# A change to a kernel

A Trainium2 kernel in Tile for eight cores. Each change is traced through the code before it is run; then its result is given, and at the end why.

## The reference

~~~python
import numpy as np
import jax
import jax.numpy as jnp
def _softmax(x, axis=-1):
    return jax.nn.softmax(x, axis=axis)
def _gelu(x):
    return jax.nn.gelu(x, approximate=True)
def _silu(x):
    return jax.nn.silu(x)
def _sigmoid(x):
    return jax.nn.sigmoid(x)
def _layernorm(x, axis=-1, eps=1e-5):
    m = jnp.mean(x, axis=axis, keepdims=True)
    v = jnp.var(x, axis=axis, keepdims=True)
    return (x - m) / jnp.sqrt(v + eps)
def _scatter_add(tgt, idx, src, axis=0):
    return tgt.at[idx].add(src)
def _segment_sum(src, seg, n):
    return jax.ops.segment_sum(src, seg, n)
kernel_name = 'mk_conv_seq_d2_conv_nchw256_8c8d96'
def setup_float32(seed: int = 0):
    np.random.seed(seed)
    _w = jnp.asarray
    def _rec_inputs():
        import jax
        import jax.numpy as jnp
        _gk = jax.random.key(0)
        x = -0.0002928 + 1 * jax.random.normal(jax.random.fold_in(_gk, 1), (4, 256, 64, 64), jnp.float32)
        return x
    x = _rec_inputs()
    def _L0_conv_setup():
        import jax, jax.numpy as jnp
        import numpy as np
        from jax import lax
        B, C, H, W = (4, 256, 64, 64)
        DN = ('NCHW', 'OIHW', 'NCHW')
        key = jax.random.key(0)
        k1, k2, k3, k4, k5 = jax.random.split(key, 5)
        x = jax.random.normal(k1, (B, C, H, W), dtype=jnp.float32)
        w1 = jax.random.normal(k2, (128, C, 7, 7), dtype=jnp.float32) * 0.02
        b1 = jax.random.normal(k3, (128,), dtype=jnp.float32) * 0.02
        w2 = jax.random.normal(k4, (49, 128, 1, 1), dtype=jnp.float32) * 0.02
        b2 = jax.random.normal(k5, (49,), dtype=jnp.float32) * 0.02
        return {'x': x, 'w1': w1, 'b1': b1, 'w2': w2, 'b2': b2}
    _L0_conv_all = _L0_conv_setup()
    _L0_conv_in = {k: v for k, v in _L0_conv_all.items() if k in ('w1', 'b1', 'w2', 'b2', )}
    del _L0_conv_all
    def _L1_conv_setup():
        import jax, jax.numpy as jnp
        import numpy as np
        EPS = 1e-05
        def _conv(x, w, stride=1, pad=0):
            return jax.lax.conv_general_dilated(x, w, window_strides=(stride, stride), padding=[(pad, pad), (pad, pad)], dimension_numbers=('NCHW', 'OIHW', 'NCHW'))
        def _bn_train(x, gamma, beta):
            mean = x.mean(axis=(0, 2, 3), keepdims=True)
            var = x.var(axis=(0, 2, 3), keepdims=True)
            xn = (x - mean) * jax.lax.rsqrt(var + EPS)
            return gamma[None, :, None, None] * xn + beta[None, :, None, None]
        key = jax.random.key(0)
        ks = jax.random.split(key, 4)
        N, Cin, H, W = (32, 256, 56, 56)
        mid = 64
        return {'x': jax.random.normal(ks[0], (N, Cin, H, W), jnp.float32), 'w1': jax.random.normal(ks[1], (mid, Cin, 1, 1), jnp.float32), 'g1': jnp.ones((mid,), jnp.float32), 'b1': jnp.zeros((mid,), jnp.float32), 'w2': jax.random.normal(ks[2], (mid, mid, 3, 3), jnp.float32), 'g2': jnp.ones((mid,), jnp.float32), 'b2': jnp.zeros((mid,), jnp.float32), 'w3': jax.random.normal(ks[3], (4 * mid, mid, 1, 1), jnp.float32), 'g3': jnp.ones((4 * mid,), jnp.float32), 'b3': jnp.zeros((4 * mid,), jnp.float32)}
    _L1_conv_all = _L1_conv_setup()
    _L1_conv_in = {k: v for k, v in _L1_conv_all.items() if k in ('w1', 'g1', 'b1', 'w2', 'g2', 'b2', 'w3', 'g3', 'b3', )}
    del _L1_conv_all
    return {
        "x": x,
        "L0_conv_w1": _L0_conv_in["w1"],
        "L0_conv_b1": _L0_conv_in["b1"],
        "L0_conv_w2": _L0_conv_in["w2"],
        "L0_conv_b2": _L0_conv_in["b2"],
        "L1_conv_w1": _L1_conv_in["w1"],
        "L1_conv_g1": _L1_conv_in["g1"],
        "L1_conv_b1": _L1_conv_in["b1"],
        "L1_conv_w2": _L1_conv_in["w2"],
        "L1_conv_g2": _L1_conv_in["g2"],
        "L1_conv_b2": _L1_conv_in["b2"],
        "L1_conv_w3": _L1_conv_in["w3"],
        "L1_conv_g3": _L1_conv_in["g3"],
        "L1_conv_b3": _L1_conv_in["b3"],
    }
def reference_float32(x, L0_conv_w1, L0_conv_b1, L0_conv_w2, L0_conv_b2, L1_conv_w1, L1_conv_g1, L1_conv_b1, L1_conv_w2, L1_conv_g2, L1_conv_b2, L1_conv_w3, L1_conv_g3, L1_conv_b3):
    import jax
    import jax.numpy as jnp
    def _L0_conv_ref(x, w1, b1, w2, b2):
        import jax, jax.numpy as jnp
        import numpy as np
        from jax import lax
        B, C, H, W = (4, 256, 64, 64)
        DN = ('NCHW', 'OIHW', 'NCHW')
        k = lax.conv_general_dilated(x, w1, window_strides=(1, 1), padding=[(6, 6), (6, 6)], rhs_dilation=(2, 2), dimension_numbers=DN) + b1[None, :, None, None]
        k = lax.conv_general_dilated(k, w2, window_strides=(1, 1), padding=[(0, 0), (0, 0)], dimension_numbers=DN) + b2[None, :, None, None]
        attn = jax.nn.softmax(k, axis=1)
        xp = jnp.pad(x, ((0, 0), (0, 0), (6, 6), (6, 6)))
        shifts = jnp.stack([xp[:, :, 2 * u:2 * u + x.shape[2], 2 * v:2 * v + x.shape[3]] for u in range(7) for v in range(7)], axis=1)
        return jnp.einsum('bkchw,bkhw->bchw', shifts, attn)
    def _L1_conv_ref(x, w1, g1, b1, w2, g2, b2, w3, g3, b3):
        import jax, jax.numpy as jnp
        import numpy as np
        EPS = 1e-05
        def _conv(x, w, stride=1, pad=0):
            return jax.lax.conv_general_dilated(x, w, window_strides=(stride, stride), padding=[(pad, pad), (pad, pad)], dimension_numbers=('NCHW', 'OIHW', 'NCHW'))
        def _bn_train(x, gamma, beta):
            mean = x.mean(axis=(0, 2, 3), keepdims=True)
            var = x.var(axis=(0, 2, 3), keepdims=True)
            xn = (x - mean) * jax.lax.rsqrt(var + EPS)
            return gamma[None, :, None, None] * xn + beta[None, :, None, None]
        residual = x
        h = jax.nn.relu(_bn_train(_conv(x, w1, 1, 0), g1, b1))
        h = jax.nn.relu(_bn_train(_conv(h, w2, 1, 1), g2, b2))
        h = _bn_train(_conv(h, w3, 1, 0), g3, b3)
        return jax.nn.relu(h + residual)
    def _gn(v, G=32, eps=1e-5):
        B_, C_, H_, W_ = v.shape
        g = v.reshape(B_, G, C_ // G, H_, W_)
        m = jnp.mean(g, axis=(2, 3, 4), keepdims=True)
        s = jnp.var(g, axis=(2, 3, 4), keepdims=True)
        return ((g - m) / jnp.sqrt(s + eps)).reshape(v.shape)
    def _ln_c(v, eps=1e-6):
        m = jnp.mean(v, axis=1, keepdims=True)
        s = jnp.var(v, axis=1, keepdims=True)
        return (v - m) / jnp.sqrt(s + eps)
    def _ln_t(v, eps=1e-5):
        m = jnp.mean(v, axis=-1, keepdims=True)
        s = jnp.var(v, axis=-1, keepdims=True)
        return (v - m) / jnp.sqrt(s + eps)
    def _to_tokens(v):
        B_, C_, H_, W_ = v.shape
        return v.reshape(B_, C_, H_ * W_).transpose(0, 2, 1)
    def _from_tokens(t, like):
        B_, C_, H_, W_ = like.shape
        return t.transpose(0, 2, 1).reshape(B_, C_, H_, W_)
    x = _L0_conv_ref(x, L0_conv_w1, L0_conv_b1, L0_conv_w2, L0_conv_b2)
    x = _L1_conv_ref(x, L1_conv_w1, L1_conv_g1, L1_conv_b1, L1_conv_w2, L1_conv_g2, L1_conv_b2, L1_conv_w3, L1_conv_g3, L1_conv_b3)
    return x
_drawn_inputs = setup_float32
def setup_float32(seed=0):
    import zlib
    import numpy as np
    out = dict(_drawn_inputs(seed))
    spreads = {'L1_conv_g1': (1.0, 0.2),
     'L1_conv_b1': (0.0, 0.1),
     'L1_conv_g2': (1.0, 0.2),
     'L1_conv_b2': (0.0, 0.1),
     'L1_conv_g3': (1.0, 0.2),
     'L1_conv_b3': (0.0, 0.1)}
    factors = {'L0_conv_b1': 8.0}
    for name, (base, spread) in spreads.items():
        noise = np.random.default_rng([zlib.crc32(name.encode()), seed]).standard_normal(out[name].shape)
        drawn = base * np.exp(spread * noise) if base else spread * noise
        out[name] = jnp.asarray(drawn.astype(out[name].dtype))
    for name, factor in factors.items():
        out[name] = (out[name] * factor).astype(out[name].dtype)
    return out
def setup_inputs():
    return {k: jnp.asarray(v).astype(jnp.bfloat16) for k, v in setup_float32(0).items()}
def reference(**inputs):
    out = reference_float32(**{k: v.astype(jnp.float32) for k, v in inputs.items()})
    return jax.tree.map(lambda v: v.astype(jnp.bfloat16), out)
~~~

## The kernel

This version passes the check below. Parts that the changes do not touch are left out, as marked.

~~~python
from contextlib import ExitStack
import ml_dtypes
import numpy as np
from concourse import bass, mybir
from concourse.kernels.custom_comms.operand import get_peer_info
from concourse.libnrt import ArmIdentity
BF = mybir.dt.bfloat16
F32 = mybir.dt.float32
ALU = mybir.AluOpType
ACT = mybir.ActivationFunctionType
ET = mybir.EngineType
AX = mybir.AxisListType
EPS = 1e-5
PAIRS = [((1, 1), (1, 2)), ((2, 1), (2, 2)), ((1, 3), (2, 3)), ((3, 1), (3, 2)), ((3, 3),)]
NT = {1: 4, 2: 4, 3: 3}
# ... lines 16 to 24 left out
def _consts():
    bf = ml_dtypes.bfloat16
    ident = np.eye(128, dtype=np.float32)
    zsel = np.zeros((128, 8, 15, 32), np.float32)
    for u in range(7):
        for v in range(7):
            for s in range(8):
                for wi in range(32):
                    if (wi - s + 3) % 8 == v:
                        zsel[u * 7 + v, s, u + 4, wi] = 1
    mask = np.zeros((128, 2, 16), np.float32)
    for q in range(128):
        for fw in range(2):
            for wl in range(16):
                mask[q, fw, wl] = abs(q % 32 - (2 * wl + fw)) <= 3
# ... lines 40 to 43 left out
        fold[64 + k, BOT, k] = 1
    cb = np.concatenate([ident, mask.reshape(128, 32), fold.reshape(128, 147)], 1).astype(bf)
    f2 = np.tile(np.eye(64, dtype=np.float32), (2, 2))
    selp = np.zeros((128, 3), np.float32)
    for r in range(8):
        selp[2 * r, 0], selp[2 * r, 1], selp[2 * r + 1, 2] = 1 / 16, -1 / 16, 1 / 16
    sel3 = np.zeros((128, 6), np.float32)
    for r in range(8):
        for m in range(2):
            sel3[4 * r + 2 * m, m] = 1 / 8
            sel3[4 * r + 2 * m, 2 + m] = -1 / 8
            sel3[4 * r + 2 * m + 1, 4 + m] = 1 / 8
    cf = np.concatenate([ident, f2, selp, sel3], 1).astype(np.float32)
# ... lines 57 to 63 stand in the diff
    es = ExitStack()
    cb_np, cf_np, z_np, hm_np = _consts()
    cb_d = nc.inline_tensor(cb_np, name="cbf")
    cf_d = nc.inline_tensor(cf_np, name="cf32")
    z_d = nc.inline_tensor(z_np, name="zsel")
    hm_d = nc.inline_tensor(hm_np, name="hmask")
    by_logical = {ArmIdentity(k, n=128).logical: ArmIdentity(k, n=128) for k in range(128)}
    pid = nc.partition_id()
    half = pid % 2
    pp = es.enter_context(tc.sbuf_pool(name="persist", bufs=1))
    R = [pp.tile([128, 8, 1024], BF, name=f"recv{k}") for k in range(4)]
    ev = [pp.tile([16 if i < 2 else 32, 128], F32, name=f"every{i}") for i in range(3)]
    halo = pp.tile([128, 64], F32, name="halo")
    cc = es.enter_context(
        tc.collective(
            replica_groups=[list(range(8))],
            shared_outs=[t[:] for t in (*R, *ev, halo)],
            sems=8,
        )
    )
# ... lines 84 to 90 stand in the diff
    fold = cb[:, 160:307].rearrange("p (a b) -> p a b", a=3)
    identf, foldf, selp, sel3 = cf[:, 0:128], cf[:, 128:256], cf[:, 256:259], cf[:, 259:265]
    xT = pp.tile([128, 4, 6, 256], BF, name="xT")
    w2T = pp.tile([128, 64], BF, name="w2T")
    w2Tp = pp.tile([128, 128], BF, name="w2Tp")
# ... lines 96 to 101 stand in the diff
    dp = es.enter_context(tc.sbuf_pool(name="dpool", bufs=1))
    ps = es.enter_context(tc.psum_pool(name="ps", bufs=1))
    psB = es.enter_context(tc.psum_pool(name="psB", bufs=3))
    def bank(name, dt=F32):
        return psB.tile([128, 512 if dt == F32 else 1024], dt, name=name, tag="b")
    acc = [ps.tile([128, 512], F32, name=f"acc{k}", tag=f"acc{k}") for k in range(5)]
    early_cm = tc.sbuf_pool(name="early", bufs=1)
    ep = early_cm.__enter__()
# ... lines 110 to 194 stand in the diff
        g32 = wp.tile([128, 3, 3, 64], BF, name="G32")
        g22 = wp.tile([128, 3, 3, 64], BF, name="G22")
        for mu in range(4):
            nc.vector.tensor_tensor(g12[:, mu], wv[:, 2 * mu, 0:6:2], wv[:, 2 * mu, 1:6:2], ALU.add)
        for mu in range(3):
            nc.vector.tensor_tensor(wu2[:, mu], wv[:, 2 * mu], wv[:, 2 * mu + 1], ALU.add)
        for mu in range(3):
            nc.vector.tensor_tensor(g22[:, mu], wu2[:, mu, 0:6:2], wu2[:, mu, 1:6:2], ALU.add)
        for mu in range(3):
            nc.vector.tensor_tensor(
                g32[:, mu], wv[:, 2 * mu + 1, 0:6:2], wv[:, 2 * mu + 1, 1:6:2], ALU.add
            )
        def g(a, b, mu, mv):
            if a == 2:
                if mu == 3:
                    return g(1, b, 3, mv)
                if b == 2:
                    return g22[:, mu, mv] if mv < 3 else wu2[:, mu, 6]
                return wu2[:, mu, 2 * mv + (b == 3)]
            u = 2 * mu + (a == 3)
            if b == 2:
                if mv == 3:
                    return wv[:, u, 6]
                return (g12 if a == 1 else g32)[:, mu, mv]
            return wv[:, u, 2 * mv + (b == 3)]
        W[m] = g
    D = {}
    def transform(m):
        xm = xr[:, m].rearrange("p (i f) w -> p i f w", f=4)
        nc.scalar.copy(ra[1][:, :, :, 6:70], xm[:, :, 2:4, :])
        nc.vector.tensor_tensor(ra[0][:, :, :, 6:70], xm[:, :, 0:2, :], xm[:, :, 2:4, :], ALU.subtract)
# ... lines 226 to 233 stand in the diff
            dst = d[:, 0:n].rearrange("p i (h w) j -> p (i h) w j", h=2)
            def tap(off, src=src, cnt=19):
                return src[:, :, off % 4 : off % 4 + 2, off // 4 : off // 4 + cnt]
            if b == 2:
                nc.scalar.copy(dst, tap(2))
            elif b == 1:
                nc.vector.tensor_tensor(dst, tap(0), tap(2), ALU.subtract)
            else:
                nc.vector.tensor_tensor(dst[:, :, :, 0:18], tap(4, cnt=18), tap(2, cnt=18), ALU.subtract)
            D[a, b] = d
    def make_xT(m):
        xm = xr[:, m].rearrange("p (r h) (w f) -> p r h f w", h=2, f=2)
        xcv = xc[:].rearrange("p (h f) r w -> p h f r w", h=2)
        for h in range(2):
            nc.gpsimd.tensor_copy(
                xcv[:, h, :, 1:23, :].rearrange("p f r w -> p r f w"), xm[:, :, h, :, :]
            )
        for c in range(4):
            b = bank("pxT", BF)
            for k in range(6):
                nc.tensor.transpose(
                    b[:, k * 128 : k * 128 + 128],
                    xc[:, c, 4 * k : 4 * k + 4, :].rearrange("p r w -> p (r w)"),
                    ident,
                )
            dst = xT[:, c, :, m * 128 : m * 128 + 128]
            src = b[:, 0:768].rearrange("p (k c) -> p k c", k=6)
            if c % 2:
# ... lines 262 to 277 stand in the diff
            seq = []
            for i in range(max(len(s0), len(s1))):
                seq += s0[i : i + 1] + s1[i : i + 1]
        else:
            s = [(pr[0], mu, mv) for mu in range(3) for mv in range(3)]
            seq = [(i % 2, p, mu, mv) for i, (p, mu, mv) in enumerate(s)]
# ... lines 284 to 289 stand in the diff
                D[a, b][:, mu : mu + 8, :, mv : mv + 16],
                start=(m == 0 and h not in seen),
                stop=(m == 1 and i == last[h]),
# ... lines 293 to 305 stand in the diff
        nc.tensor.transpose(pw1[:, m * 64 : m * 64 + 64], w1c[:, m * 128 : m * 128 + 128], ident[0:64, 0:64])
    nc.scalar.copy(w1cT[:].rearrange("p m o -> p (m o)"), pw1[:, 0:128])
    w2d = ep.tile([64, 9, 2, 64], BF, name="w2d")
    for h in range(2):
        nc.gpsimd.tensor_copy(w2d[:, :, h, :], w2c[:].rearrange("o i t -> o t i"))
    pw2 = bank("pw2c", BF)
    for t in range(9):
        nc.tensor.transpose(
            pw2[:, t * 64 : t * 64 + 64], w2d[:, t].rearrange("o h i -> o (h i)"), ident[0:64, 0:64]
        )
    tv = pw2[:, 0:576].rearrange("p (y x o) -> p y x o", y=3, x=3)
    nc.vector.tensor_copy(WB[0:64, 0, :, 0:64], tv[0:64, 1])
    nc.vector.tensor_copy(WB[0:64, 0, :, 64:128], tv[0:64, 0])
    nc.vector.tensor_copy(WB[0:64, 1, :, 64:128], tv[0:64, 2])
    nc.vector.tensor_copy(WB[64:128, 0, :, 0:64], tv[64:128, 0])
    nc.vector.tensor_copy(WB[64:128, 1, :, 0:64], tv[64:128, 2])
    nc.vector.tensor_copy(WB[64:128, 1, :, 64:128], tv[64:128, 1])
    w3d = ep.tile([128, 2, 2, 64], BF, name="w3d")
    for h in range(2):
        nc.gpsimd.tensor_copy(w3d[:, :, h, :], w3c[:])
    pw3 = bank("pw3c", BF)
    for m in range(2):
        nc.tensor.transpose(
# ... lines 329 to 340 stand in the diff
        if k == 1:
            nc.scalar.activation(p[:], acc[k][:], ACT.Identity, bias=bcol[:])
# ... lines 343 to 349 stand in the diff
            for i, (k, f) in enumerate(lst):
                nc.tensor.matmul(
                    L[:, t * 49 : t * 49 + 49],
                    P[k][:, t * 128 : t * 128 + 128],
                    fold[:, f],
                    start=(t == 0 and i == 0),
                    stop=(i == len(lst) - 1),
                    skip_group_check=True,
                )
        Lv = L[:, 0:196].rearrange("p (t k) -> p t k", t=4)
        mx = lp.tile([128, 4], F32, name="mx", bufs=2)
        nc.vector.reduce_max(mx[:], Lv, axis=AX.X)
        e = lp.tile([128, 4, 49], F32, name="e", bufs=2)
        nc.vector.tensor_tensor(e[:], Lv, mx[:].unsqueeze(2).to_broadcast([128, 4, 49]), ALU.subtract)
        nc.scalar.activation(e[:], e[:], ACT.Exp)
        sm = lp.tile([128, 4], F32, name="sm", bufs=2)
        nc.vector.tensor_reduce(sm[:], e[:], axis=AX.X, op=ALU.add)
# ... lines 367 to 372 stand in the diff
        aT = lp.tile([49, 8, 4, 16], BF, name="aT", bufs=2)
        nc.scalar.copy(aT[:].rearrange("p a b c -> p (a b c)"), pt[0:49, 0:512])
        for b in range(3):
            rhs_ok = [rh for rh in range(2) if (2 * rh + fh, b) not in ((0, 2), (3, 0))]
            G = bank("G")
            Gv = G[:].rearrange("p (r t c j s) -> p r t c j s", r=2, t=4, c=4, j=4)
            av = aT[:].rearrange("p (t r) c (j s) -> p r t c s j", r=2, s=4)
            for rh in rhs_ok:
                r = 2 * rh + fh
                for s4 in range(4):
                    s = 2 * s4 + fw
                    ri = 4 * (b - 1) - r + 7
                    nc.tensor.matmul(
                        Gv[:, rh, :, :, :, s4],
                        zs[0:49, s, ri : ri + 4, :].rearrange("p a b -> p (a b)"),
                        av[:, rh, :, :, s4, :],
                        start=True,
                        stop=True,
                        skip_group_check=True,
                    )
            r0, r1 = rhs_ok[0], rhs_ok[-1] + 1
            n = (r1 - r0) * 16
            nc.vector.tensor_tensor(
                A[fh][:, b, r0:r1].rearrange("p r t c (w f) -> p f (r t c) w", f=2)[:, fw],
                G[:, r0 * 256 : r1 * 256].rearrange("p (g w) -> p g w", w=16),
# ... lines 398 to 407 stand in the diff
                bv = b[:].rearrange("p (t r h w f) -> p t h f r w", t=2, r=2, h=2, f=2)
                first = True
                for t2 in range(2):
                    t = tp * 2 + t2
                    for c in range(4):
                        for db in (1, 0, 2):
                            rs = slice(0, 2)
                            if (fh, db) == (0, 2):
                                rs = slice(1, 2)
                            if (fh, db) == (1, 0):
                                rs = slice(0, 1)
                            nc.tensor.matmul(
                                bv[:, t2, c // 2, c % 2, rs, :],
                                xT[:, c, t + db, m * 128 : m * 128 + 128],
                                A[fh][:, db, rs, t, c, :],
                                start=first,
                                stop=(db == 2),
                                skip_group_check=True,
                            )
                            first = False
                dst = Y[:, m].rearrange("p (g f) w -> p g (f w)", f=4)[
                    :, 4 * tp : 4 * tp + 4, 128 * fh : 128 * fh + 128
                ]
                src = b[:].rearrange("p (g w) -> p g w", g=4)
                if tp == 0:
# ... lines 433 to 462 stand in the diff
        pr = bank(f"prow{i}")
        nc.tensor.matmul(pr[0:ncol, 0:128], st[:, 0:ncol], fold_m, start=True, stop=True)
        row = small(ncol, 128, f"row{i}")
        nc.vector.tensor_copy(row[:], pr[0:ncol, 0:128])
        inc = cc.remote_dma_broadcast_einops(
            ev[i][:], row[:], remote_sem=sem_st[i], repeat="R s f -> S (R s) f"
        )
        return inc
    def bn_local(i, tiles):
        bs = lp.tile([128, len(tiles), 6], F32, name=f"bs{i}")
        for j, t in enumerate(tiles):
            nc.vector.bn_stats(bs[:, j], t)
        st = small(128, 2, f"st{i}")
        nc.vector.bn_aggr(st[:], bs[:].rearrange("p a b -> p (a b)"))
        nc.vector.scalar_tensor_tensor(st[:, 1:2], st[:, 0:1], st[:, 0:1], st[:, 1:2], ALU.mult, ALU.add)
        return st
    def bn_affine(i):
        pg = bank(f"pg{i}")
        nc.tensor.matmul(pg[:, 0:3], ev[i][:], selp[0:16, :], start=True, stop=True)
        v = small(128, 1, f"v{i}")
        sc = small(128, 1, f"sc{i}")
        bi = small(128, 1, f"bi{i}")
        nc.vector.tensor_scalar(v[:], pg[:, 1:2], pg[:, 0:1], pg[:, 2:3], ALU.mult, ALU.add)
        nc.vector.tensor_scalar(v[:], v[:], 0.0, EPS, ALU.max, ALU.add)
        nc.vector.reciprocal(v[:], v[:])
        nc.scalar.sqrt(v[:], v[:])
        nc.vector.tensor_tensor(sc[:], v[:], gb[:, 2 * i : 2 * i + 1], ALU.mult)
# ... lines 490 to 498 stand in the diff
        info = get_peer_info(arm.pa, peer.pa)
        cc.remote_dma(
            halo[:],
            edge[:],
            remote_sem=sem_halo,
            pid=info.peer_pid,
            routing_id=info.peer_routing_id,
            dma_engine_mask=info.peer_dma_mask,
        )
    cc.wait_inc(sem_st[0], inc0, acquire=[ev[0][:]])
    cc.wait_inc(sem_halo, 16, acquire=[halo[:]])
    sc, bi = bn_affine(0)
# ... lines 511 to 534 stand in the diff
        n = 0
        for bl in range(2):
            for dx in range(3):
                nc.tensor.matmul(
                    c2[:],
                    WB[:, bl, dx, :],
                    S[:, 8 * jh + bl : 8 * jh + bl + 8, dx : dx + 64],
                    start=(n == 0),
                    stop=(n == 5),
                )
                n += 1
        C2.append(c2)
    st = bn_local(1, [c[:] for c in C2])
    inc1 = stats_exchange(1, st, 2, foldf)
# ... lines 549 to 583 stand in the diff
    nc.tensor.matmul(pg[:, 0:6], ev[2][:], sel3[0:32, :], start=True, stop=True)
    g3 = small(128, 6, "g3")
    nc.vector.tensor_copy(g3[:], pg[:, 0:6])
    v3 = small(128, 2, "v3")
    sc3 = small(128, 2, "sc3")
    bi3 = small(128, 2, "bi3")
    nc.vector.tensor_tensor(v3[:], g3[:, 0:2], g3[:, 2:4], ALU.mult)
    nc.vector.tensor_tensor(v3[:], v3[:], g3[:, 4:6], ALU.add)
    nc.vector.tensor_scalar(v3[:], v3[:], 0.0, EPS, ALU.max, ALU.add)
    nc.vector.reciprocal(v3[:], v3[:])
    nc.scalar.sqrt(v3[:], v3[:])
# ... lines 595 to 630 stand in the diff
                    for i in range(1, 8)
                )
                cc.wait_inc(sem_r[k], n, acquire=[R[k][:]])
# ... lines 634 to 647 stand in the diff
                    dma_engine_mask=info.peer_dma_mask,
                )
    es.close()
~~~

## The check

Each version is built for the chip and then run in the instruction-level simulator with its race detector on. The run must end, and the outputs must be finite and agree with the reference within bounds. A version can fail by a data race, a semaphore race, a deadlock, NaN or inf, wrong values, a read of memory that it has not written, or a refusal by the build. The simulator fills memory that was never written with NaN and refuses most reads of bytes that still belong to an earlier tile. Tile gives a tile its slot at its first write; tiles of one tag take their slots in the order in which the code first writes them, while other ready work may be reordered; a deadlock over slots is found when the kernel is built.

## Change 1, to the kernel above

~~~diff
--- before.py
+++ after.py
@@ -57,7 +57,7 @@
     hm = np.zeros((2, 128), np.float32)
     hm[0, :64] = 1
     hm[1, 64:] = 1
-    return cb, cf, zsel.reshape(128, -1).astype(bf), hm
+    return cb, cf, zsel[:49].reshape(49, -1).astype(bf), hm
 def kernel(tc, ins, outs):
     nc = tc.nc
     out = outs[0]
@@ -84,7 +84,7 @@
     sem_st, sem_halo, sem_r = cc.sems[0:3], cc.sems[3], cc.sems[4:8]
     cb = pp.tile([128, 128 + 32 + 147], BF, name="cb")
     cf = pp.tile([128, 256 + 9], F32, name="cf")
-    zs = pp.tile([128, 8, 15, 32], BF, name="zs")
+    zs = pp.tile([49, 8, 15, 32], BF, name="zs")
     hmask = pp.tile([128, 1], F32, name="hmask_t")
     ident = cb[:, 0:128]
     mask = cb[:, 128:160].rearrange("p (a b) -> p a b", a=2)
@@ -96,6 +96,7 @@
     bcol = pp.tile([128, 1], F32, name="bcol")
     w1cT = pp.tile([128, 2, 64], BF, name="w1cT")
     w3T = pp.tile([128, 256], BF, name="w3T")
+    w3z = pp.tile([128, 2, 256], BF, name="w3z")
     WB = pp.tile([128, 2, 3, 128], BF, name="WB")
     gb = pp.tile([128, 8], F32, name="gb")
     wp = es.enter_context(tc.sbuf_pool(name="wpool", bufs=2))
@@ -110,85 +111,91 @@
     xr = ep.tile([128, 2, 44, 64], BF, name="xr")
     ra = [ep.tile([128, 11, 2, 76], BF, name=f"ra{a}") for a in range(3)]
     xc = ep.tile([128, 4, 24, 32], BF, name="xc")
+    for h in range(2):
+        nc.vector.memset(xr[:, :, 38 * h : 38 * h + 6, :], 0.0)
     for t in ra:
-        nc.gpsimd.memset(t[:], 0.0)
-    nc.vector.memset(xr[:, 0], 0.0)
-    nc.vector.memset(xr[:, 1], 0.0)
-    nc.gpsimd.memset(xc[:], 0.0)
+        nc.gpsimd.memset(t[:, :, :, 0:6], 0.0)
+        nc.gpsimd.memset(t[:, :, :, 70:76], 0.0)
+    for r in (0, 23):
+        nc.gpsimd.memset(xc[:, :, r, :], 0.0)
     x = ins["x"]
     def load_x(m):
-        cs = slice(m * 128, m * 128 + 128)
-        nc.sync.dma_start(out=xr[:, m, 6:38, :], in_=x[0, cs, bass.ds(half * 32, 32), :])
         nc.sync.dma_start(
-            out=xr[:, m, bass.ds(38 - 38 * half, 6), :], in_=x[0, cs, bass.ds(32 - 6 * half, 6), :]
+            out=xr[:, m, bass.ds(6 - 6 * half, 38), :],
+            in_=x[0, m * 128 : m * 128 + 128, bass.ds(half * 26, 38), :],
         )
     w1d = ins["L0_conv_w1"]
-    def load_w1(m):
-        t = ep.tile([128, 128, 49], BF, name="w1raw", bufs=2)
+    w1t = [ep.tile([128, 128, 49], BF, name="w1raw", bufs=2) for _ in range(2)]
+    def load_w1(m, c0, c1):
         nc.sync.dma_start(
-            out=t[:].rearrange("o c t -> o (c t)"),
-            in_=w1d[:, m * 128 : m * 128 + 128].rearrange("o c u v -> o (c u v)"),
-        )
-        return t
+            out=w1t[m][:, c0:c1].rearrange("o c t -> o (c t)"),
+            in_=w1d[:, m * 128 + c0 : m * 128 + c1].rearrange("o c u v -> o (c u v)"),
+        )
     w2raw = ep.tile([49, 128], BF, name="w2raw")
     b1c = ep.tile([128, 1], BF, name="b1c")
     b2c = ep.tile([128, 1], BF, name="b2c")
-    nc.vector.memset(b2c[:], 0.0)
     nc.vector.memset(w2T[:], 0.0)
     nc.vector.memset(w2Tp[:], 0.0)
-    nc.vector.memset(WB[:], 0.0)
+    nc.vector.memset(b2c[:], 0.0)
+    load_w1(0, 0, 64)
     nc.scalar.dma_start(out=cb[:], in_=cb_d[:, :])
     nc.scalar.dma_start(out=w2raw[:], in_=ins["L0_conv_w2"].rearrange("k o a b -> k (o a b)"))
     load_x(0)
-    w1t = [load_w1(0)]
-    nc.scalar.dma_start(out=b1c[:], in_=ins["L0_conv_b1"].rearrange("(o a) -> o a", a=1))
-    nc.scalar.dma_start(out=b2c[64:113, :], in_=ins["L0_conv_b2"].rearrange("(o a) -> o a", a=1))
+    load_w1(0, 64, 128)
     load_x(1)
-    w1t.append(load_w1(1))
+    load_w1(1, 0, 128)
+    nc.sync.dma_start(out=b1c[:], in_=ins["L0_conv_b1"].rearrange("(o a) -> o a", a=1))
+    nc.sync.dma_start(out=b2c[64:113, :], in_=ins["L0_conv_b2"].rearrange("(o a) -> o a", a=1))
     nc.sync.dma_start(out=zs[:].rearrange("p a b c -> p (a b c)"), in_=z_d[:, :])
     nc.sync.dma_start(out=cf[:], in_=cf_d[:, :])
     nc.sync.dma_start(out=hmask[:], in_=hm_d[bass.ds(half, 1), :].rearrange("a p -> p a"))
+    w1c = ep.tile([64, 256], BF, name="w1c")
+    nc.sync.dma_start(out=w1c[:], in_=ins["L1_conv_w1"].rearrange("o c a b -> o (c a b)"))
+    w2c = ep.tile([64, 64, 9], BF, name="w2c")
+    nc.sync.dma_start(
+        out=w2c[:].rearrange("o i t -> o (i t)"), in_=ins["L1_conv_w2"].rearrange("o i a b -> o (i a b)")
+    )
+    w3c = ep.tile([128, 2, 64], BF, name="w3c")
+    nc.sync.dma_start(out=w3c[:], in_=ins["L1_conv_w3"].rearrange("(m o) c a b -> o m (c a b)", m=2))
     gbr = ep.tile([128, 8], BF, name="gbr")
     for i, nm in enumerate(("g1", "b1", "g2", "b2")):
         for h in range(2):
-            nc.gpsimd.dma_start(
+            nc.sync.dma_start(
                 out=gbr[h * 64 : h * 64 + 64, i : i + 1],
                 in_=ins["L1_conv_" + nm].rearrange("(o a) -> o a", a=1),
             )
     for i, nm in enumerate(("g3", "b3")):
-        nc.gpsimd.dma_start(
+        nc.sync.dma_start(
             out=gbr[:, 4 + 2 * i : 6 + 2 * i], in_=ins["L1_conv_" + nm].rearrange("(m o) -> o m", m=2)
         )
-    w1c = ep.tile([64, 256], BF, name="w1c")
-    nc.gpsimd.dma_start(out=w1c[:], in_=ins["L1_conv_w1"].rearrange("o c a b -> o (c a b)"))
-    w2c = ep.tile([64, 64, 9], BF, name="w2c")
-    nc.gpsimd.dma_start(
-        out=w2c[:].rearrange("o i t -> o (i t)"), in_=ins["L1_conv_w2"].rearrange("o i a b -> o (i a b)")
-    )
-    w3c = ep.tile([128, 2, 64], BF, name="w3c")
-    nc.gpsimd.dma_start(out=w3c[:], in_=ins["L1_conv_w3"].rearrange("(m o) c a b -> o m (c a b)", m=2))
+    nc.gpsimd.memset(WB[:], 0.0)
+    nc.gpsimd.memset(w3z[:], 0.0)
+    es.enter_context(tc.manual_schedule(engines={ET.PE}))
     pw = bank("pw2", BF)
     nc.tensor.transpose(pw[:, 0:49], w2raw[:, :], ident[0:49, 0:49])
     nc.vector.tensor_copy(w2T[:, 0:49], pw[:, 0:49])
     nc.vector.tensor_copy(w2Tp[:, 64:113], pw[:, 0:49])
-    pb = bank("pbias")
-    nc.tensor.matmul(pb[:, 0:1], w2Tp[:], b1c[:], start=True, stop=True)
-    nc.vector.tensor_tensor(bcol[:], pb[:, 0:1], b2c[:], ALU.add)
+    def make_bias():
+        pb = bank("pbias")
+        nc.tensor.matmul(pb[:, 0:1], w2Tp[:], b1c[:], start=True, stop=True)
+        nc.vector.tensor_tensor(bcol[:], pb[:, 0:1], b2c[:], ALU.add)
     W = {}
     def fuse(m):
         w = wp.tile([128, 49, 64], BF, name="W")
+        nc.gpsimd.memset(w[:, :, 49:64], 0.0)
         for t0 in range(0, 49, 8):
             n = min(8, 49 - t0)
             b = bank("pfuse")
             for t in range(n):
                 nc.tensor.matmul(
-                    b[:, t * 64 : t * 64 + 64], w1t[m][:, :, t0 + t], w2T[:], start=True, stop=True
+                    b[:, t * 64 : t * 64 + 49], w1t[m][:, :, t0 + t], w2T[:, 0:49], start=True, stop=True
                 )
-            dst = w[:, t0 : t0 + n, :].rearrange("p a b -> p (a b)")
+            dst = w[:, t0 : t0 + n, 0:49]
+            src = b[:, 0 : n * 64].rearrange("p (t k) -> p t k", k=64)[:, :, 0:49]
             if (t0 // 8) % 2:
-                nc.vector.tensor_copy(dst, b[:, 0 : n * 64])
+                nc.vector.tensor_copy(dst, src)
             else:
-                nc.scalar.copy(dst, b[:, 0 : n * 64])
+                nc.scalar.copy(dst, src)
         wv = w[:].rearrange("p (u v) k -> p u v k", u=7)
         wu2 = wp.tile([128, 3, 7, 64], BF, name="WU2")
         g12 = wp.tile([128, 4, 3, 64], BF, name="G12")
@@ -226,8 +233,8 @@
         nc.vector.tensor_tensor(
             ra[2][:, 0:10, :, 6:70], xm[:, 1:11, 0:2, :], xm[:, 0:10, 2:4, :], ALU.subtract
         )
-        for prod in [p for pr in PAIRS for p in pr]:
-            a, b = prod
+    def transform_pair(m, k):
+        for a, b in PAIRS[k]:
             d = dp.tile([128, 11, 4, 19], BF, name=f"D{a}{b}")
             n = 11 if a < 3 else 10
             src = ra[a - 1][:, 0:n].rearrange("p i h w -> p (i h) w").rearrange("p g (j f) -> p g f j", f=4)
@@ -262,16 +269,9 @@
                 nc.vector.tensor_copy(dst, src)
             else:
                 nc.scalar.copy(dst, src)
-    def conv(m, k):
+    def conv(m, k, lo=0, hi=None):
         pr = PAIRS[k]
         if len(pr) == 2:
-            seq = [
-                (h, pr[h], mu, mv)
-                for mu in range(NT[pr[0][0]])
-                for mv in range(NT[pr[0][1]])
-                for h in range(2)
-                if mu < NT[pr[h][0]] and mv < NT[pr[h][1]]
-            ]
             a0, a1 = pr
             s0 = [(0, a0, mu, mv) for mu in range(NT[a0[0]]) for mv in range(NT[a0[1]])]
             s1 = [(1, a1, mu, mv) for mu in range(NT[a1[0]]) for mv in range(NT[a1[1]])]
@@ -284,6 +284,9 @@
         last = {h: max(i for i, q in enumerate(seq) if q[0] == h) for h in range(2)}
         seen = set()
         for i, (h, (a, b), mu, mv) in enumerate(seq):
+            if not lo <= i < (len(seq) if hi is None else hi):
+                seen.add(h)
+                continue
             nc.tensor.matmul(
                 acc[k][h * 64 : h * 64 + 64, :],
                 W[m](a, b, mu, mv),
@@ -293,13 +296,24 @@
             )
             seen.add(h)
     transform(0)
+    for k in range(5):
+        transform_pair(0, k)
     fuse(0)
-    for k in range(5):
-        conv(0, k)
+    conv(0, 0)
+    transform(1)
+    transform_pair(1, 0)
+    conv(0, 1)
+    transform_pair(1, 1)
     make_xT(0)
-    transform(1)
+    conv(0, 2)
     fuse(1)
+    transform_pair(1, 2)
+    make_bias()
+    conv(0, 3)
+    transform_pair(1, 3)
     make_xT(1)
+    conv(0, 4)
+    transform_pair(1, 4)
     nc.vector.tensor_copy(gb[:], gbr[:])
     pw1 = bank("pw1c", BF)
     for m in range(2):
@@ -329,12 +343,15 @@
             pw3[:, m * 128 : m * 128 + 128], w3d[:, m].rearrange("o h c -> o (h c)"), ident
         )
     nc.scalar.copy(w3T[:], pw3[:, 0:256])
+    for h in range(2):
+        nc.gpsimd.tensor_copy(w3z[64 * h : 64 * h + 64, h, :], w3T[64 * h : 64 * h + 64, :])
     early_cm.__exit__(None, None, None)
     lp = es.enter_context(tc.sbuf_pool(name="late", bufs=1, reuse_waits="tile"))
     A = [lp.tile([128, 3, 2, 4, 4, 32], BF, name=f"A{f}") for f in range(2)]
     Y = lp.tile([128, 2, 32, 64], BF, name="Y")
     S = lp.tile([128, 17, 66], BF, name="S")
-    nc.gpsimd.memset(S[:], 0.0)
+    nc.gpsimd.memset(S[:, :, 0:1], 0.0)
+    nc.gpsimd.memset(S[:, :, 65:66], 0.0)
     P = {}
     def evacP(k):
         p = lp.tile([128, 512], BF, name=f"P{k}")
@@ -343,7 +360,8 @@
         else:
             nc.scalar.copy(p[:], acc[k][:])
         P[k] = p
-    def phase(fh, fw):
+    AT = {}
+    def phaseL(fh, fw):
         L = bank("L")
         lst = PHASE[fh, fw]
         for t in range(4):
@@ -367,6 +385,9 @@
         nc.vector.reciprocal(sm[:], sm[:])
         at = lp.tile([128, 4, 49], BF, name="at", bufs=2)
         nc.vector.tensor_tensor(at[:], e[:], sm[:].unsqueeze(2).to_broadcast([128, 4, 49]), ALU.mult)
+        AT[fh, fw] = at
+    def phaseG(fh, fw):
+        at = AT[fh, fw]
         pt = bank("pat", BF)
         for t in range(4):
             nc.tensor.transpose(pt[0:49, t * 128 : t * 128 + 128], at[:, t, :], ident)
@@ -398,10 +419,19 @@
                 mask[:, fw].unsqueeze(1).to_broadcast([128, n, 16]),
                 ALU.mult,
             )
-    H1 = {}
+    HX = ps.tile([128, 512], F32, name="HX", tag="acc0")
+    HZ = ps.tile([128, 512], F32, name="HZ", tag="acc1")
+    def conv1(dst, hp, row, i0, n, p0, first):
+        for m in range(2):
+            nc.tensor.matmul(
+                dst[hp * 64 : hp * 64 + 64, p0 * 64 : (p0 + n) * 64],
+                w1cT[:, m, :],
+                Y[:, m].rearrange("p (i f) w -> p i f w", f=4)[:, i0 : i0 + n, row, :],
+                start=(m == 0 and first),
+                stop=(m == 1),
+                skip_group_check=True,
+            )
     def involute(fh):
-        h1 = ps.tile([128, 512], F32, name=f"H1_{fh}", tag=f"acc{fh}")
-        H1[fh] = h1
         for m in range(2):
             for tp in range(2):
                 b = bank("py")
@@ -433,30 +463,33 @@
                     nc.vector.tensor_copy(dst, src)
                 else:
                     nc.scalar.copy(dst, src)
-        for hp in range(2):
-            for m in range(2):
-                nc.tensor.matmul(
-                    h1[hp * 64 : hp * 64 + 64, :],
-                    w1cT[:, m, :],
-                    Y[:, m].rearrange("p (i f) w -> p i f w", f=4)[:, :, 2 * fh + hp, :],
-                    start=(m == 0),
-                    stop=(m == 1),
-                )
-    for k in range(2):
-        conv(1, k)
-        evacP(k)
-    phase(0, 0)
-    conv(1, 2)
+    conv(1, 0)
+    evacP(0)
+    conv(1, 1)
+    evacP(1)
+    conv(1, 2, 0, 12)
+    phaseL(0, 0)
+    conv(1, 2, 12)
     evacP(2)
-    phase(0, 1)
-    conv(1, 3)
+    conv(1, 3, 0, 14)
+    phaseL(0, 1)
+    phaseG(0, 0)
+    conv(1, 3, 14)
     evacP(3)
-    phase(1, 0)
-    involute(0)
     conv(1, 4)
     evacP(4)
-    phase(1, 1)
+    phaseL(1, 0)
+    phaseG(0, 1)
+    phaseL(1, 1)
+    involute(0)
+    phaseG(1, 0)
+    conv1(HX, 1, 1, 0, 8, 0, True)
+    conv1(HZ, 0, 0, 0, 8, 0, True)
+    phaseG(1, 1)
     involute(1)
+    conv1(HZ, 1, 3, 0, 7, 1, True)
+    conv1(HZ, 1, 3, 7, 1, 0, False)
+    conv1(HX, 0, 2, 0, 8, 0, True)
     def small(n, cols, name):
         return lp.tile([n, cols], F32, name=name)
     def stats_exchange(i, st, ncol, fold_m):
@@ -490,9 +523,8 @@
         nc.vector.tensor_scalar(bi[:], pg[:, 1:2], sc[:], gb[:, 2 * i + 1 : 2 * i + 2], ALU.mult, ALU.add)
         return sc, bi
     edge = small(128, 64, "edge")
-    nc.scalar.copy(edge[0:64, :], H1[0][0:64, 0:64])
-    nc.scalar.copy(edge[64:128, :], H1[1][64:128, 448:512])
-    st = bn_local(0, [H1[0][:], H1[1][:]])
+    nc.scalar.copy(edge[:], HZ[:, 0:64])
+    st = bn_local(0, [HZ[:], HX[:]])
     inc0 = stats_exchange(0, st, 2, foldf)
     for arm in tc.SwitchCoreId([ET.Pool], n=128):
         peer = by_logical[arm.logical ^ 1]
@@ -511,24 +543,17 @@
     scm = small(128, 2, "scm")
     nc.vector.tensor_tensor(scm[:, 0:1], sc[:], hmask[:], ALU.mult)
     nc.vector.tensor_tensor(scm[:, 1:2], bi[:], hmask[:], ALU.mult)
-    for fh in range(2):
-        hv = H1[fh][:].rearrange("p (i w) -> p i w", i=8)
-        nc.scalar.activation(
-            S[0:64, fh : fh + 15 : 2, 1:65], hv[0:64], ACT.Relu, bias=bi[0:64], scale=sc[0:64]
-        )
-        nc.scalar.activation(
-            S[64:128, fh + 1 : fh + 16 : 2, 1:65],
-            hv[64:128],
-            ACT.Relu,
-            bias=bi[64:128],
-            scale=sc[64:128],
-        )
-    nc.scalar.activation(
-        S[0:64, 16, 1:65], halo[0:64], ACT.Relu, bias=scm[0:64, 1:2], scale=scm[0:64, 0:1]
-    )
-    nc.scalar.activation(
-        S[64:128, 0, 1:65], halo[64:128], ACT.Relu, bias=scm[64:128, 1:2], scale=scm[64:128, 0:1]
-    )
+    xv = HX[:].rearrange("p (i w) -> p i w", i=8)
+    zv = HZ[:].rearrange("p (i w) -> p i w", i=8)
+    nc.vector.tensor_scalar(S[:, 2:15:2, 1:65], zv[:, 1:8], sc[:], bi[:], ALU.mult, ALU.add)
+    nc.vector.tensor_scalar(S[:, 2:15:2, 1:65], S[:, 2:15:2, 1:65], 0.0, None, ALU.max)
+    nc.scalar.activation(S[:, 1:16:2, 1:65], xv, ACT.Relu, bias=bi[:], scale=sc[:])
+    nc.scalar.activation(S[0:64, 0, 1:65], zv[0:64, 0], ACT.Relu, bias=bi[0:64], scale=sc[0:64])
+    nc.scalar.activation(S[64:128, 16, 1:65], zv[64:128, 0], ACT.Relu, bias=bi[64:128], scale=sc[64:128])
+    for hs, slot in ((slice(0, 64), 16), (slice(64, 128), 0)):
+        hv = S[hs, slot, 1:65]
+        nc.gpsimd.tensor_scalar(hv, halo[hs], scm[hs, 0:1], scm[hs, 1:2], ALU.mult, ALU.add)
+        nc.gpsimd.tensor_scalar(hv, hv, 0.0, None, ALU.max)
     C2 = []
     for jh in range(2):
         c2 = ps.tile([128, 512], F32, name=f"C2_{jh}", tag=f"acc{2 + jh}")
@@ -549,35 +574,51 @@
     cc.wait_inc(sem_st[1], inc1, acquire=[ev[1][:]])
     sc, bi = bn_affine(1)
     H2 = []
+    hs = small(128, 2, "hs")
     for jh in range(2):
         h2 = lp.tile([128, 512], BF, name=f"H2_{jh}")
-        nc.scalar.activation(h2[:], C2[jh][:], ACT.Relu, bias=bi[:], scale=sc[:])
+        nc.scalar.activation(h2[:], C2[jh][:], ACT.Relu, bias=bi[:], scale=sc[:], accum_out=hs[:, jh : jh + 1])
         H2.append(h2)
-    slots = [("acc0", ps), ("acc1", ps), ("acc4", ps), ("acc2", ps), ("acc3", ps)]
+    slots = ["acc0", "acc1", "acc4", "acc2", "acc3"]
     cnt = [0]
-    def conv3(m, jh, par):
-        tag = slots[cnt[0] % 5][0]
+    def conv3(m, q):
+        tag = slots[cnt[0] % 5]
         cnt[0] += 1
         t = ps.tile([128, 512], F32, name="c3", tag=tag)
-        nc.tensor.matmul(
-            t[:],
-            w3T[par * 64 : par * 64 + 64, m * 128 : m * 128 + 128],
-            H2[jh][par * 64 : par * 64 + 64, :],
-            start=True,
-            stop=True,
-        )
+        for par in range(2):
+            nc.tensor.matmul(
+                t[:].rearrange("p (j r w) -> p r j w", r=2, w=64)[:, par],
+                w3z[:, par, m * 128 : m * 128 + 128],
+                H2[q // 2][:, 256 * (q % 2) : 256 * (q % 2) + 256],
+                start=(par == 0),
+                stop=True,
+                skip_group_check=True,
+            )
         return t
-    bs3 = lp.tile([128, 2, 4, 6], F32, name="bs3")
-    for jh in range(2):
-        for m in range(2):
-            for par in range(2):
-                t = conv3(m, jh, par)
-                nc.vector.bn_stats(bs3[:, m, 2 * jh + par], t[:])
+    bs3 = lp.tile([128, 4, 6], F32, name="bs3")
+    sq3 = small(128, 4, "sq3")
+    for q in range(4):
+        t = conv3(0, q)
+        nc.vector.bn_stats(bs3[:, q], t[:])
+        t = conv3(1, q)
+        junk = lp.tile([128, 512], BF, name="junk", bufs=2)
+        nc.scalar.activation(junk[:], t[:], ACT.Square, accum_out=sq3[:, q : q + 1])
+    hst = small(128, 1, "hst")
+    hsb = lp.tile([128, 2], BF, name="hsb")
+    nc.vector.tensor_tensor(hst[:], hs[:, 0:1], hs[:, 1:2], ALU.add)
+    nc.vector.tensor_copy(hsb[:, 0:1], hst[:])
+    nc.vector.tensor_tensor(hsb[:, 1:2], hst[:], hsb[:, 0:1], ALU.subtract)
+    pm = bank("pm")
+    for i in range(2):
+        nc.tensor.matmul(pm[:, 0:1], w3T[:, 128:256], hsb[:, i : i + 1], start=(i == 0), stop=(i == 1))
     st3 = small(128, 4, "st3")
-    for m in range(2):
-        s = st3[:, 2 * m : 2 * m + 2]
-        nc.vector.bn_aggr(s, bs3[:, m].rearrange("p a b -> p (a b)"))
-        nc.vector.scalar_tensor_tensor(s[:, 1:2], s[:, 0:1], s[:, 0:1], s[:, 1:2], ALU.mult, ALU.add)
+    nc.vector.tensor_scalar(st3[:, 2:3], pm[:, 0:1], 1 / 2048, None, ALU.mult)
+    nc.vector.tensor_reduce(st3[:, 3:4], sq3[:], axis=AX.X, op=ALU.add)
+    nc.vector.tensor_scalar(st3[:, 3:4], st3[:, 3:4], 1 / 2048, None, ALU.mult)
+    nc.vector.bn_aggr(st3[:, 0:2], bs3[:].rearrange("p a b -> p (a b)"))
+    nc.vector.scalar_tensor_tensor(
+        st3[:, 1:2], st3[:, 0:1], st3[:, 0:1], st3[:, 1:2], ALU.mult, ALU.add
+    )
     inc2 = stats_exchange(2, st3, 4, identf)
     cc.wait_inc(sem_st[2], inc2, acquire=[ev[2][:]])
     pg = bank("pg3")
@@ -595,36 +636,30 @@
     nc.vector.tensor_tensor(sc3[:], v3[:], gb[:, 4:6], ALU.mult)
     nc.vector.tensor_tensor(bi3[:], g3[:, 2:4], sc3[:], ALU.mult)
     nc.vector.tensor_tensor(bi3[:], bi3[:], gb[:, 6:8], ALU.add)
-    F = [lp.tile([128, 16, 64], BF, name=f"F{k}") for k in range(4)]
-    for k in range(4):
-        jh, m = k // 2, k % 2
-        for par in range(2):
-            t = conv3(m, jh, par)
+    F = [lp.tile([128, 2, 512], BF, name=f"F{k}") for k in range(4)]
+    for q in range(4):
+        for m in range(2):
+            t = conv3(m, q)
             tmp = lp.tile([128, 512], F32, name="ftmp", bufs=3)
             nc.vector.scalar_tensor_tensor(
-                tmp[:].rearrange("p (j w) -> p j w", j=8),
-                t[:].rearrange("p (j w) -> p j w", j=8),
+                tmp[:],
+                t[:],
                 sc3[:, m : m + 1],
-                Y[:, m, 16 * jh + par : 16 * jh + 16 : 2, :],
+                Y[:, m, 8 * q : 8 * q + 8, :].rearrange("p h w -> p (h w)"),
                 ALU.mult,
                 ALU.add,
             )
-            nc.scalar.activation(
-                F[k][:, par:16:2, :],
-                tmp[:].rearrange("p (j w) -> p j w", j=8),
-                ACT.Relu,
-                bias=bi3[:, m : m + 1],
-            )
-    def dst(r, k):
-        jh, m = k // 2, k % 2
-        h = 32 * (r % 2) + 16 * jh
-        return out[r // 2, m * 128 : m * 128 + 128, h : h + 16, :].rearrange("c h w -> c (h w)")
+            nc.scalar.activation(F[q][:, m], tmp[:], ACT.Relu, bias=bi3[:, m : m + 1])
+    def dst(r, q):
+        h = 32 * (r % 2) + 8 * q
+        return out[r // 2, :, h : h + 8, :].rearrange("(m c) h w -> c m (h w)", m=2)
     for arm in tc.SwitchCoreId([ET.Pool, ET.SP, ET.Activation], n=128):
         r = arm.logical % 8
         if r == 0:
             q = 0
             for k in range(4):
-                nc.sync.dma_start(out=dst(0, k), in_=F[k][:].rearrange("p h w -> p (h w)"))
+                for m in range(2):
+                    (nc.sync if m else nc.scalar).dma_start(out=dst(0, k)[:, m], in_=F[k][:, m])
             for k in range(4):
                 n = sum(
                     bin(get_peer_info(by_logical[arm.logical + i].pa, arm.pa).peer_dma_mask).count("1")
@@ -634,14 +669,14 @@
                 for i in range(1, 8):
                     q += 1
                     eng = nc.sync if q % 2 else nc.scalar
-                    eng.dma_start(out=dst(i, k), in_=R[k][:, i, :])
+                    eng.dma_start(out=dst(i, k), in_=R[k][:, i, :].rearrange("p (m f) -> p m f", m=2))
         else:
             peer = by_logical[arm.logical - r]
             info = get_peer_info(arm.pa, peer.pa)
             for k in range(4):
                 cc.remote_dma(
                     R[k][:, r, :],
-                    F[k][:].rearrange("p h w -> p (h w)"),
+                    F[k][:].rearrange("p m f -> p (m f)"),
                     remote_sem=sem_r[k],
                     pid=info.peer_pid,
                     routing_id=info.peer_routing_id,
~~~

### Trace

1. Hunks, in order.
 - `zsel[:49]`, with `zs` cut to 49 partitions. New persistent tile `w3z` [128,2,256].
 - Narrower memsets on `xr`, `ra`, `xc`. One 38-row load per `m`. `w1raw` loaded in pieces. Parameter loads moved to `nc.sync`. PE put under `manual_schedule`.
 - `fuse` writes 49 of every 64 columns. `transform` is split into pairs; `conv` gains `lo/hi`; the first half is reordered.
 - `S` gets border memsets only. `phase` becomes `phaseL`/`phaseG`.
 - `H1` becomes `HX` (tag acc0) and `HZ` (acc1). `edge`, the `S` fill and the halo fill change.
 - `conv3` writes interleaved rows by way of `w3z`. Stats for m=1 come from `accum_out`. `F`, `dst` and the output DMAs are reshaped.

2. Are all bytes of `xr` written? The memsets cover rows 0–5 and 38–43. For half=0 the DMA writes rows 6–43 from x rows 0–37; for half=1, rows 0–37 from x rows 26–63. The old layout put x row `half*32` at xr row 6; 26+6=32 agrees. Row 44 is never passed. The overlapping memsets are traced first, so the DMA is ordered after them.

3. `ra`: columns 6:70 are written by `transform`, and 0:6 and 70:76 are memset for every row. `ra[2]` index 10 has no interior, but `n = 11 if a < 3 else 10` keeps it unread. `xc` rows 1:23 are copied (22 row pairs of 44) and rows 0 and 23 are memset. `zs` is read only as `zs[0:49, ...]`.

4. `w1raw`: both tiles are made at once, but first writes come as `load_w1(0, 0, 64)` and then `load_w1(1, 0, 128)`, which suits two slots. `fuse(0)` reads all 128 c, written by two DMAs it depends on. In `fuse`, columns 49:64 of `w` come from the gpsimd memset and 0:49 from the bank view; the last trip t0=48 has n=1. Only written PSUM columns are read. `b1c` is filled whole by its DMA; `b2c` outside 64:113 by its memset, traced before.

5. `D` is re-tiled with one buffer while conv(0,·) goes on: does a later conv pick up the wrong tile? `transform_pair(1, 0)` replaces D11 and D12 after `conv(0, 0)`, their only m=0 user, was traced. Pair 1 replaces D21/D22 after `conv(0, 1)`, and pair 4 follows `conv(0, 4)`. `transform(1)` rewrites `ra` after all five m=0 pairs were traced, so each D holds m=0 data. The PE order needs nothing that comes later: conv(0,k) frees D, then the pair is written, then conv(1,k) reads it.

6. Split convs: pair 2 has 12+12=24 items, cut at 12; pair 3 has 24, cut at 14. For m=1 `start` is always False, so skipping cannot lose a start; `last` is taken over the full sequence. `phaseL(0,0)` still follows `evacP(1)`, (0,1) follows `evacP(2)`, and (1,0) and (1,1) follow `evacP(4)`, none earlier than before.

7. `at` has two slots and four tiles. Could tile 3 wait for a reader that PE issues later? Tile 3 (1,0) takes the slot of (0,0), read by `phaseG(0, 0)`, already traced. Tile 4 takes that of (0,1), whose `phaseG(0, 1)` precedes `phaseL(1, 1)`. No cycle. `involute(0)` comes after both fh=0 G phases.

8. `HX`/`HZ` are declared early on tags acc0 and acc1, but first written after `evacP(0)` and `evacP(1)`; slots go at first write. Later tags: C2 uses acc2/acc3 after their evacuations, and the fourth `conv3` uses acc2 once `H2[0]` has read C2_0.

9. Accumulation bits in HZ high: `conv1(HZ, 1, 3, 0, 7, 1, True)` starts at columns 64:512 and clears the bank over partitions 64–127. The second call has `first` False on columns 0:64. The Trainium skill's PSUM page says a clear bit makes a matmul without `first_mm` overwrite, so m=0 overwrites and m=1 adds. HZ low lies in other quadrants and keeps its sum.

10. Row mapping. Formerly S low slot s held row 2s and S high slot s held row 2s−1. HX low i is row 4i+2, high 4i+1: slot 2i+1 gives both. HZ low p is row 4p, high p (p≥1) is row 4p−1: slot 2p. HZ column block 0 holds row 0 low and row 31 high, going to slots 0 and 16. `edge` is the same two rows. Halo slots are 16 low and 0 high. Every slot's columns 1:65 are thus written, and 0 and 65 are memset.

11. ACT and DVE both read HZ (`edge` against `bn_stats`; the slot 0 and 16 activations against `tensor_scalar`), a collision if unordered. Tile serializes two engines on a bank within a tensor, so these are ordered. The gpsimd halo ops touch `halo`, `scm` and `S`, all SBUF, after `cc.wait_inc(sem_halo, 16, acquire=[halo[:]])`.

12. `conv3`: `w3z[:, par]` is zero on the other 64 partitions, so K=128 selects parity `par`. par=0 starts and fills its strided columns; par=1 finds clear bits and overwrites its own. The output has 4×64 elements against 256 moving ones; the passing `c2[:]` pairs 512 flat with 8×64, so equal counts suffice. Output row is 8q+2j+par, matching `Y[:, m, 8 * q : 8 * q + 8, :]`.

13. Stats for m=1: `hs` sums ReLU over 1024 columns per jh; `w3T` holds the weights on both halves, so contraction adds both parities; 1/2048 = 1/(32·64). The ScalarE table page says the accumulator adds fp32 results, whereas `conv3` uses bf16 `h2`: does the mean shift? Only by averaged rounding, small against the spread. The hi/lo split in `hsb` keeps the sum. `sq3`/2048 is E[x²]; columns 2 and 3 of `st3` keep the old order, as `sel3` expects.

14. Outputs: `F[q][:, m]` flattens to (m f), received as `R[k][:, i, :]` with the same split, and `dst` gives c, m, (h w). ACT and SP are both in the switch. Space: `w3z` adds 1 KiB and `junk` 2 KiB, with visible pools near 190 KiB at most of about 208.

15. `tensor_scalar(..., 0.0, None, ALU.max)` leaves out the second op; the printed code does not show that default, so some build risk remains. The riskiest new access is the start-less write of HZ columns 0:64, closed by `conv1(HZ, 1, 3, 0, 7, 1, True)` clearing the bank just before. No fault is found; a pass is expected.

Verdict before the run: it passes the check (chance of passing: 84 in 100).

### Result

The version passed the check.

## Why change 1 passed

A near version gave wrong values:

~~~text
AssertionError: relative error 5.057265e-01 > 2e-2
assert 0.5057265176280386 < 0.02
~~~

From that version to this one:

~~~diff
--- before.py
+++ after.py
@@ -234,6 +234,6 @@
             ra[2][:, 0:10, :, 6:70], xm[:, 1:11, 0:2, :], xm[:, 0:10, 2:4, :], ALU.subtract
         )
-        for prod in [p for pr in PAIRS for p in pr]:
-            a, b = prod
+    def transform_pair(m, k):
+        for a, b in PAIRS[k]:
             d = dp.tile([128, 11, 4, 19], BF, name=f"D{a}{b}")
             n = 11 if a < 3 else 10
@@ -297,15 +297,22 @@
             seen.add(h)
     transform(0)
+    for k in range(5):
+        transform_pair(0, k)
     fuse(0)
     conv(0, 0)
+    transform(1)
+    transform_pair(1, 0)
     conv(0, 1)
+    transform_pair(1, 1)
     make_xT(0)
-    transform(1)
     conv(0, 2)
     fuse(1)
+    transform_pair(1, 2)
     make_bias()
     conv(0, 3)
+    transform_pair(1, 3)
     make_xT(1)
     conv(0, 4)
+    transform_pair(1, 4)
     nc.vector.tensor_copy(gb[:], gbr[:])
     pw1 = bank("pw1c", BF)
~~~

The near version broke at the dictionary `D`. `conv` picks its moving operand by Python lookup, `D[a, b][:, mu : mu + 8, :, mv : mv + 16]`, so it reads whichever tile is under that key when the call is traced. Of the two operands only `W[m]` carries `m`.

In the near version `transform(m)` built all nine products, and `transform(1)` stood before `conv(0, 2)`. So `conv(0, 2)`, `conv(0, 3)` and `conv(0, 4)` multiplied `W[0]` by data of channels 128–255. Tile ordered those reads correctly after the new writes, so the run met no race, only `relative error 5.057265e-01 > 2e-2`. The message names no line; the differing lines give this cause.

Here `transform(1)` refills only `ra`, after every `transform_pair(0, k)` has been traced. Each `transform_pair(1, k)` stands after `conv(0, k)` and before `conv(1, k)`, so `D` holds m=0 for the first and m=1 for the second. The one-buffer D tiles are then rewritten once the earlier conv has read them. The rule comes from the code: a key means its last assignment in trace order, and dependency tracking cannot mend the wrong tile.

On a chip. No chip run of this version is shown, and a pass in the simulator leaves that open.

The trace in hindsight. Step 5 decided it: it asked whether a later conv picks up the wrong tile and closed that with the pair order, the very lines the near version lacks.

Step 13 is false in "`hs` sums ReLU over 1024 columns per jh": each `h2` is [128, 512], so it is 512 columns per jh and 1024 over both. Two parities make 2048, so the 1/2048 stands.

The result settles step 15's doubt about `tensor_scalar(..., 0.0, None, ALU.max)`: it builds and gives right values. It also settles step 12's guess that equal element counts suffice, and shows that the shift step 13 weighed, a mean from unrounded ReLU sums beside bf16 `h2`, leaves the outputs within the bound. Step 14's space total was an estimate; the build found room.

To carry over. When a producer is moved ahead of remaining consumers that look up tiles in a Python dictionary, check for each consumer which assignment to that key was traced last, since ordered accesses can still reach the wrong data.
